# A change to a kernel

A Trainium2 kernel in raw Bass. Each change is traced through the code before it is run; then its result is given, and at the end why.

## The inputs

The reference program's inputs, by name, type and shape:

~~~text
x: float32 [2, 256, 512]
ctx_4096: float32 [2, 512, 512]
L0_attn_Wq: float32 [512, 4096]
L0_attn_bq: float32 [4096]
L0_attn_Wk: float32 [512, 4096]
L0_attn_bk: float32 [4096]
L0_attn_Wv: float32 [512, 4096]
L0_attn_bv: float32 [4096]
L0_attn_Wo: float32 [4096, 512]
L0_attn_bo: float32 [512]
L0_attn_gq: float32 [4096]
L0_attn_gk: float32 [4096]
L0_xattn_x1_scale: float32 [1]
L0_xattn_x1_zp: float32 [1]
L0_xattn_x2_scale: float32 [1]
L0_xattn_x2_zp: float32 [1]
L0_ffn_base_W: float32 [512, 512]
L0_ffn_base_b: float32 [512]
L0_ffn_router_W: float32 [15, 512]
L0_ffn_router_b: float32 [15]
L0_ffn_A: float32 [8, 16, 512]
L0_ffn_B: float32 [8, 512, 16]
L0_ffn_expert_map: int32 [15]
~~~

## The kernel

This version passes the check below. Parts that the changes do not touch are left out, as marked.

~~~python
from contextlib import ExitStack
import concourse.bass as bass
from concourse import mybir
F32 = mybir.dt.float32
F32R = mybir.dt.float32r
BF16 = mybir.dt.bfloat16
I32 = mybir.dt.int32
ALU = mybir.AluOpType
ACT = mybir.ActivationFunctionType
AX = mybir.AxisListType
P = 128
B, S, D = 2, 256, 512
T = B * S
NT = T // P
NC = D // P
SKV = 512
NH, DH = 32, 128
NP = NH // 2
NS = 2 * NH
PW = 2 * DH
INNER = NH * DH
NE, RK, NR = 8, 16, 15
RA = P + NR + 1
EPS_LN, EPS_RMS = 1e-5, 1e-6
ROUND = 12582912.0
WARM_UP = 10
MID = 128.0
QMIN, QMAX = 0.0, 255.0
U1 = 2 * NH
def decoder_layer(nc, x, ctx_t, wk, wq, wv, wo, bk, bq, bv, bo, gk, gq, qscal, ra_w, base_b, router_b, bm_w,
                  expert_map, out):
    st = ExitStack()
    with st:
        def sem(name):
            return st.enter_context(nc.semaphore(name))
        def bank(name, shape, dt=F32):
            return st.enter_context(nc.psum_tensor(name, shape, dt))
        base = (nc.sbuf_base + 63) // 64 * 64
        top = [base]
        def place(name, shape, dt, at=None):
            size = {F32: 4, F32R: 4, BF16: 2, I32: 4}[dt]
            for n in shape[1:]:
                size *= n
            if at is None:
                at = top[0]
                top[0] += (size + 31) // 32 * 32
            return nc.alloc_sbuf_tensor_at(name, shape, dt, offset=at), at
        def here(name, shape, dt, at=None):
            return place(name, shape, dt, at)[0]
        xnt_hi = here("xnt_hi", [P, NC, T], F32R)
        xnt_lo = here("xnt_lo", [P, NC, T], F32R)
        k_all, k_at = place("k_all", [P, NH, T], F32)
        q_all, q_at = place("q_all", [P, NH, T], F32)
        v_hi, vh_at = place("v_hi", [P, 2, NT, PW], F32R)
        v_lo, vl_at = place("v_lo", [P, 2, NT, PW], F32R)
        k_hi = here("k_hi", [P, T], F32R)
        k_lo = here("k_lo", [P, T], F32R)
        q_hi, qh_at = place("q_hi", [P, T], F32R)
        q_lo, ql_at = place("q_lo", [P, T], F32R)
        pt_hi, pt_at = place("pt_hi", [P, 2, S], F32R)
        pt_lo = here("pt_lo", [P, 2, S], F32R)
        o_hi = here("o_hi", [P, T], F32R)
        o_lo = here("o_lo", [P, T], F32R)
        wo_hi = here("wo_hi", [P, D], F32R)
        wo_lo = here("wo_lo", [P, D], F32R)
        raw, raw_at = place("raw", [P, 4, 512], F32)
        probs = here("probs", [P, 2, 2, S], F32, raw_at + 2 * 2048)
        w_hi = here("w_hi", [P, 2, NC * PW], F32R)
        w_lo = here("w_lo", [P, 2, NC * PW], F32R)
        ident = here("ident", [P, P], F32)
        ident_r = here("ident_r", [P, P], F32R)
        ident_b = here("ident_b", [P, P], BF16)
        ones = here("ones", [P, P], F32)
        bk_c = here("bk_c", [P, NH], F32)
        bq_c = here("bq_c", [P, NH], F32)
        bv_c = here("bv_c", [P, NH], F32)
        g_c = here("g_c", [P, NH], F32)
        gq_c = here("gq_c", [P, NH], F32)
        mhalf = here("mhalf", [P, NT], F32)
        ssq = here("ssq", [P, NT], F32)
        rk_t = here("rk_t", [P, NT], F32)
        rq_t = here("rq_t", [P, NT], F32)
        nmax = here("nmax", [P, 2, 2], F32)
        nbias = here("nbias", [P, 2, 2], F32)
        rsum = here("rsum", [P, 2, 2], F32)
        rinv = here("rinv", [P, 2, 2], F32)
        stats = here("stats", [P, NT, 6], F32)
        mv = here("mv", [P, NT, 2], F32)
        vare = here("vare", [P, NT], F32)
        rstd = here("rstd", [P, NT], F32)
        qs_b = here("qs_b", [P, 4], F32)
        qc = here("qc", [P, 8], F32)
        assert top[0] <= nc.sbuf_usable_end, (top[0], nc.sbuf_usable_end)
        half = NT * PW * 4
        acc_k = here("acc_k", [P, T], F32, vh_at + half)
        acc_q = here("acc_q", [P, T], F32, vh_at + half + 2048)
        rkb = here("rkb", [P, T], F32, vl_at + half)
        diag = here("diag", [P, NT, P], F32, vl_at + half + 2048)
        square = here("square", [P, 2, T], F32, pt_at)
        xin = here("xin", [P, NT, D], F32, q_at + (NH - NT) * T * 4)
        KS = T * 4
        ctx_f = here("ctx_f", [P, B * NC, SKV], F32, q_at)
        ctx_k = here("ctx_k", [P, B * NC, SKV], BF16, q_at + 8 * KS)
        xb = here("xb", [P, NT, D], F32, q_at + 12 * KS)
        xb_lo = here("xb_lo", [P, NT, D], F32R, q_at + 12 * KS)
        xb_hi = here("xb_hi", [P, NT, D], F32R, q_at + 16 * KS)
        bo_b = here("bo_b", [P, D], F32, q_at + 20 * KS)
        ctx_kept = nc.dram_tensor("ctx_kept", (P, B * NC, SKV), BF16, kind="Internal").ap()
        x_res = here("x_res", [P, NT, D], F32, k_at)
        rb_b = here("rb_b", [P, NR], F32, k_at + 12 * KS)
        em_i = here("em_i", [P, NR], I32, k_at + 12 * KS + 64)
        bb_b = here("bb_b", [P, D], F32, k_at + 14 * KS)
        bm_f = here("bm_f", [P, D], F32, k_at + 15 * KS)
        ra_f = here("ra_f", [P, NC * RA], F32, k_at + 16 * KS)
        ctx_q = here("ctx_q", [P, B * NC, SKV], BF16, k_at + 18 * KS)
        xn = here("xn", [P, NT, D], F32, q_at)
        q1 = here("q1", [P, NT, D], BF16, q_at + 4 * KS)
        q1t = here("q1t", [P, NT, NC, P], BF16, q_at + 6 * KS)
        corr = here("corr", [P, B, SKV], F32, q_at + 8 * KS)
        hw = here("hw", [P, NT, P], F32, q_at + 10 * KS)
        ones_b = here("ones_b", [P, P], BF16, q_at + 11 * KS)
        small_at = q_at + 12 * KS
        emf = here("emf", [P, NR], F32, small_at)
        onehot = here("onehot", [P, NE, NR], F32, small_at + 128)
        logit = here("logit", [P, NT, NR], F32, small_at + 1024)
        pr = here("pr", [P, NT, NR], F32, small_at + 1536)
        top8 = here("top8", [P, NT, 8], F32, small_at + 2048)
        cut = here("cut", [P, NT, NR], F32, small_at + 2304)
        kept = here("kept", [P, NT, NR], F32, small_at + 2560)
        spread = here("spread", [P, NT, NE, NR], F32, small_at + 3072)
        gate = here("gate", [P, NT, NE], F32, small_at + 5120)
        fsm = here("fsm", [P, 3 * NT], F32, small_at + 5376)
        cs = here("cs", [P, NT], F32, small_at + 5888)
        cm = here("cm", [P, NT], F32, small_at + 5952)
# ... lines 135 to 146 left out
        hwt_lo = here("hwt_lo", [P, NT, P], F32R, ql_at)
        acc = [bank(f"acc{t}", [P, D]) for t in range(NT)]
        p_v = bank("p_v", [P, 2, PW])
        p_s = bank("p_s", [P, 2, S])
# ... lines 151 to 207 left out
        chain = sem("chain")
# ... lines 209 to 236 left out
        low_rank_ready = sem("low_rank_ready")
        max_taken = sem("max_taken")
        router_exp_done = sem("router_exp_done")
        experts_marked = sem("experts_marked")
# ... lines 241 to 246 left out
        def last_halves():
            return [p_flat[NT - 1][:, 0:PW], acc[1][:, 0:PW]]
        def out_parts():
            whole = [(t, slice(0, D), p_flat[t]) for t in range(NT - 1)]
            return whole + [(NT - 1, slice(g * PW, (g + 1) * PW), half) for g, half in enumerate(last_halves())]
        def peeled(n, first, end):
            return isinstance(n, int) and first <= n < end
        def head(a, h):
            return a[:, bass.ds(h, 1), :].rearrange("p a t -> p (a t)")
        def column(a, h):
            return a[:, bass.ds(h, 1)]
        def parts(n):
            return [w[:, n, 0:NC * DH].rearrange("p (c n) -> p c n", c=NC) for w in (w_hi, w_lo)]
        def pair_parts(n):
            return [w[:, n, :].rearrange("p (c n) -> p c n", c=NC) for w in (w_hi, w_lo)]
        block = st.enter_context(nc.Block())
        @block.sync
        def _(sp):
# ... lines 265 to 270 left out
            def load_heads(w, i, before):
                for r in range(4):
                    sp.wait_ge(w_lo_dve, before + 4 * i + r - 3)
                    sp.dma_start(raw[:, r, :], w[bass.ds(4 * i + r, 1)].rearrange("a p n -> (a p) n")
                                 ).then_inc(w_landed[r], 16)
# ... lines 276 to 289 left out
            def load_wv(pair, c, n):
                sp.dma_start(raw[:, n, :], wv[bass.ds(2 * pair + c, 1)].rearrange("a p n -> (a p) n")
                             ).then_inc(w_landed[n], 16)
            def load_wo(h):
                sp.dma_start(raw[:, 1, :], wo[bass.ds(h, 1)].rearrange("a p n -> (a p) n")
                             ).then_inc(w_landed[1], 16)
# ... lines 296 to 298 left out
            def pair_loads(p):
                for j in range(3 if peeled(p, NP - 1, NP) else 4):
                    if peeled(p, 0, 1) and j < 2:
                        sp.wait_ge(w_lo_dve, U1 + 3 + j)
                    else:
                        sp.wait_ge(w_lo_pool, 4 * p + j - 1)
                    if j % 2:
                        load_wo(2 * p + j // 2)
                    else:
                        load_wv(p + 2, j // 2, 0)
# ... lines 309 to 317 left out
            sp.dma_start(bb_b[:], base_b.partition_broadcast(P)).then_inc(base_b_landed, 16)
            sp.dma_start(rb_b[:], router_b.partition_broadcast(P)).then_inc(router_b_landed, 16)
            sp.dma_start(em_i[:], expert_map.partition_broadcast(P)).then_inc(map_landed, 16)
            pair_loads(11)
# ... lines 322 to 332 left out
        def column_sums(pe, b):
            if b == 0:
                pe.wait_ge(ctx_back, 16)
                pe.wait_ge(ones_b_made, 1)
            for c in range(NC):
                mm = pe.matmul(p_flat[1 + b], ones_b[:], ctx_q[:, b * NC + c, :], start=(c == 0), stop=(c == NC - 1))
            mm.then_inc(col_sums_ready, 1)
        def add_column_part(pe, t):
            pe.wait_ge(linear_done, t + 1)
            pe.matmul(acc[t][:], ident[:], corr[:, t // 2, :], start=False, stop=True, skip_group_check=True)
        def transpose_q1(pe, t):
            pe.wait_ge(q1_done, t + 1)
            if t >= 2:
                pe.wait_ge(scaled_done, t - 1)
            for c in range(NC):
                mm = pe.transpose(p_flat[2 + t % 2].bitcast(BF16)[:, c * P:(c + 1) * P],
                                  q1[:, t, c * P:(c + 1) * P], ident_b[:])
            mm.then_inc(q1t_ready, 1)
        def quant_product(pe, t):
            pe.wait_ge(q1t_out, t + 1)
            for c in range(NC):
                pe.matmul(p_flat[t % 2], q1t[:, t, c, :], ctx_q[:, t // 2 * NC + c, :], start=(c == 0),
                          stop=(c == NC - 1))
            for c in range(NC):
                mm = pe.matmul(p_flat[2 + t % 2][:, 511:512], q1t[:, t, c, :], ones_b[:, 0:1],
                               start=(c == 0), stop=(c == NC - 1))
            mm.then_inc(product_ready, 1)
        def transpose_x3(pe, t):
            pe.wait_ge(x3_normed, t + 1)
            for c in range(NC):
                mm = pe.transpose(acc[t][:, c * P:(c + 1) * P], xn[:, t, c * P:(c + 1) * P], ident[:])
            mm.then_inc(x3t_ready, 1)
        def low_rank(pe, t):
# ... lines 366 to 370 left out
            tt = slice(t * P, (t + 1) * P)
            dst = acc[t][:, 0:RA]
            for c in range(NC):
                pe.matmul(dst, xnt_hi[:, c, tt], hi[:, c, :], start=(c == 0), stop=False)
# ... lines 375 to 393 left out
        def _(pe):
# ... lines 395 to 397 left out
            for t in range(NT):
                pe.wait_ge(ln_done, t + 1)
                for c in range(NC):
                    mm = pe.transpose(acc[t][:, c * P:(c + 1) * P], xin[:, t, c * P:(c + 1) * P], ident[:])
                mm.then_inc(xt_ready, 1)
            def project(i, r, before):
# ... lines 404 to 421 left out
            def sum_squares(sums, dst, n):
                pe.wait_ge(summed, n)
                for t in range(NT):
                    mm = pe.matmul(dst[:, t:t + 1], sums[:, t * P:(t + 1) * P], ones[:, 0:1],
                                   start=True, stop=True)
                mm.then_inc(ssq_ready, 1)
# ... lines 428 to 433 left out
            for r in range(4):
                pe.wait_ge(xb_lo_done, r + 1)
                for part in (xb_hi, xb_lo):
                    mm = pe.matmul(acc[r][:], ident_r[:], part[:, r, :], start=(part is xb_hi), stop=False,
                                   skip_group_check=True)
                mm.then_inc(xb_added, 1)
# ... lines 440 to 464 left out
            def transpose_probs(s, b):
                pe.wait_ge(p_normed, s + 1)
                for m in range(2):
                    for a in range(2):
                        mm = pe.transpose(p_t[:, m, a * P:(a + 1) * P],
                                          probs[:, b, a, m * P:(m + 1) * P], ident[:])
                mm.then_inc(pt_ready, 1)
# ... lines 472 to 486 left out
            def project_out(h, b, last):
# ... lines 488 to 495 left out
                for t in (2 * b, 2 * b + 1):
                    tt = slice(t * P, (t + 1) * P)
                    pe.matmul(acc[t][:], oh[:, tt], wh[:], start=False, stop=False, skip_group_check=True)
                    pe.matmul(acc[t][:], ol[:, tt], wh[:], start=False, stop=False, skip_group_check=True)
                    mm = pe.matmul(acc[t][:], oh[:, tt], wl[:], start=False, stop=last,
                                   skip_group_check=True)
                    if last:
# ... lines 503 to 579 left out
            for t in range(NT):
                mm = pe.transpose(acc[0][:, t * P:(t + 1) * P], hw[:, t, :], ident[:])
            mm.then_inc(hwt_ready, 1)
            base_out(pe, 3)
# ... lines 584 to 591 left out
        def _(act):
            def weights_hi(i, r, before, landed):
                u = before + 4 * i + r
                act.wait_ge(w_landed[r], 16 * (landed + i + 1))
                if not peeled(u, 0, 2):
                    act.wait_ge(proj_ready, u - 1)
                act.copy(w_hi[:, r % 2, 0:NC * DH], raw[:, r, :]).then_inc(w_hi_done, 1)
# ... lines 599 to 615 left out
            for t in range(NT):
                act.wait_ge(xt_ready, t + 1)
                act.copy(xnt_hi[:, :, t * P:(t + 1) * P], acc[t][:].rearrange("p (c n) -> p c n", c=NC)
                         ).then_inc(xt_hi, 1)
            weights_hi(0, 1, 0, 0)
# ... lines 621 to 641 left out
            def pair_weights_hi(n, buf, half_, landed):
                act.wait_ge(w_landed[n], 16 * (NH // 2 + landed))
                act.copy(w_hi[:, buf, half_ * 512:(half_ + 1) * 512], raw[:, n, :]).then_inc(w_hi_done, 1)
            def split_k_hi(h):
                act.copy(k_hi[:], head(k_all, h)).then_inc(kq_hi, 1)
            def split_q_hi(h):
                act.copy(q_hi[:], head(q_all, h)).then_inc(kq_hi, 1)
            def v_half_hi(pair, e, par):
                act.wait_ge(v_ready, 2 * pair + e + 1)
                act.copy(v_hi[:, par, 2 * e:2 * e + 2, :], p_v[:]).then_inc(v_hi_done, 1)
            def exps(h, b):
                s = 2 * h + b
                act.wait_ge(nb_done, s + 1)
                for a in range(2):
                    act.activation(probs[:, b, a, :], p_s[:, a, :], ACT.Exp, bias=nbias[:, b, a:a + 1],
                                   scale=rq_t[:, 2 * b + a:2 * b + a + 1], accum_out=rsum[:, b, a:a + 1]
                                   ).then_inc(exp_done, 1)
# ... lines 659 to 672 left out
            def column_part(b):
                act.wait_ge(col_sums_ready, b + 1)
                act.activation(corr[:, b, :], p_flat[1 + b], ACT.Identity, scale=qc[:, 3:4], bias=qc[:, 6:7]
                               ).then_inc(col_part_done, 1)
            def last_out_hi(b):
                act.wait_ge(pv_done, NS - 1 + b)
                cols = slice(b * S, (b + 1) * S)
                act.activation(o_last_hi[:, cols], (p_o[:] if b == 0 else p_flat[0])[:, cols], ACT.Identity,
                               bias=bv_c[:, NH - 1:NH]).then_inc(o_hi_done, 1)
# ... lines 682 to 731 left out
            def linear(t):
                act.wait_ge(coef_ready, t // 2 + 1)
                act.activation(xn[:, t, :], acc[t][:], ACT.Identity, scale=cs[:, t:t + 1], bias=cb[:, t:t + 1]
                               ).then_inc(linear_done, 1)
            def q1_out(t):
                act.wait_ge(q1t_ready, t + 1)
                act.copy(q1t[:, t, :, :].rearrange("p c n -> p (c n)"), p_flat[2 + t % 2].bitcast(BF16)[:, 0:D]
                         ).then_inc(q1t_out, 1)
            def scaled(t):
                act.wait_ge(product_ready, t + 1)
                act.activation(rsd[:, t:t + 1], p_flat[2 + t % 2][:, 511:512], ACT.Copy, scale=qc[:, 5:6]
                               ).then_inc(row_part_done, 1)
                act.wait_ge(row_part_done, t + 1)
                act.activation(xn[:, t, :], p_flat[t % 2], ACT.Identity, scale=qc[:, 2:3], bias=rsd[:, t:t + 1]
                               ).then_inc(scaled_done, 1)
            def normalise(t):
                act.wait_ge(coef_ready, 3 + t)
                act.activation(xn[:, t, :], x_res[:, t, :], ACT.Identity, scale=rstd[:, t:t + 1],
                               bias=cb[:, t:t + 1]).then_inc(x3_normed, 1)
            def x3_hi(t):
                act.wait_ge(x3t_ready, t + 1)
                act.copy(xnt_hi[:, :, t * P:(t + 1) * P], acc[t][:].rearrange("p (c n) -> p c n", c=NC)
                         ).then_inc(x3_hi_done, 1)
            for t in (0, 1):
                linear(t)
            for t in (0, 1):
                q1_out(t)
            for t in (2, 3):
                linear(t)
            for t in (0, 1):
                scaled(t)
            for t in (2, 3):
                q1_out(t)
            normalise(0)
            scaled(2)
            x3_hi(0)
            normalise(1)
            scaled(3)
            x3_hi(1)
            normalise(2)
            normalise(3)
            x3_hi(2)
            x3_hi(3)
            act.wait_ge(max_taken, 1)
            act.activation(pr[:], logit[:], ACT.Exp).then_inc(router_exp_done, 1)
            act.wait_ge(hwt_ready, 1)
            act.copy(hwt_hi[:].rearrange("p t n -> p (t n)"), acc[0][:]).then_inc(hwt_hi_done, 1)
        @block.gpsimd
        def _(pool):
            made = sem("made")
            pool.memset(ident[:], 0.0).then_inc(made, 1)
            pool.memset(mhalf[:], -0.5).then_inc(made, 1)
            pool.memset(ones[:], 1.0).then_inc(made, 1)
            pool.memset(acc_k[:], 0.0).then_inc(made, 1)
            pool.memset(acc_q[:], 0.0).then_inc(made, 1)
            pool.wait_ge(made, 5)
            pool.affine_select(out=ident[:], in_=ident[:], compare_op=ALU.not_equal, fill=1.0, base=0,
                               pattern=[[-1, P]], channel_multiplier=1).then_inc(consts_made, 1)
            for t in range(NT):
                pool.wait_ge(ln_var, t + 1)
                pool.tensor_tensor(rstd[:, t:t + 1], vare[:, t:t + 1], mhalf[:, t:t + 1], ALU.pow
                                   ).then_inc(ln_rstd, 1)
            pool.wait_ge(consts_made, 1)
            pool.tensor_copy(ident_b[:], ident[:]).then_inc(consts_made, 1)
            def add_square(i, r, before, sums):
                u = before + 4 * i + r
                pool.wait_ge(squared, u + 1)
                if not peeled(u, 0, 1):
                    pool.wait_ge(summed, u)
                pool.tensor_tensor(sums[:], sums[:], square[:, r % 2, :], ALU.add).then_inc(summed, 1)
            for r in range(4):
                add_square(0, r, 0, acc_k)
            with pool.Fori(1, NH // 4) as i:
                for r in range(4):
                    add_square(i, r, 0, acc_k)
            pool.wait_ge(ssq_out, 1)
            pool.tensor_tensor(rk_t[:], ssq[:], mhalf[:], ALU.pow).then_inc(rms_done, 1)
            for r in range(4):
                add_square(0, r, NH, acc_q)
            with pool.Fori(1, NH // 4) as i:
                for r in range(4):
                    add_square(i, r, NH, acc_q)
            def chunk_lo(dst, hi, slot, n):
                pool.wait_ge(w_hi_done, U1 + n + 1)
                pool.tensor_tensor(dst, raw[:, slot, :], hi, ALU.subtract).then_inc(w_lo_pool, 1)
            def pair_chunk_lo(buf, half_, slot, n):
                cols = slice(half_ * 512, (half_ + 1) * 512)
                chunk_lo(w_lo[:, buf, cols], w_hi[:, buf, cols], slot, n)
            def split_kq_lo(h):
                pool.wait_ge(kq_hi, 2 * h + 1)
                pool.tensor_tensor(k_lo[:], head(k_all, h), k_hi[:], ALU.subtract).then_inc(kq_lo, 1)
                pool.wait_ge(kq_hi, 2 * h + 2)
                pool.tensor_tensor(q_lo[:], head(q_all, h), q_hi[:], ALU.subtract).then_inc(kq_lo, 1)
            pool.wait_ge(ssq_out, 2)
            pool.tensor_tensor(rq_t[:], ssq[:], mhalf[:], ALU.pow).then_inc(rms_done, 1)
            def mark_experts():
                pool.wait_ge(map_landed, 16)
                pool.tensor_copy(emf[:], em_i[:]).then_inc(made, 1)
                pool.wait_ge(made, 6)
                for e in range(NE):
                    ins = pool.tensor_scalar(onehot[:, e, :], emf[:], float(e), None, ALU.is_equal)
                ins.then_inc(experts_marked, 1)
            def split_low_rank():
                pool.wait_ge(rab_hi_done, 1)
                pool.tensor_tensor(ra_lo[:], ra_f[:], ra_hi[:], ALU.subtract).then_inc(rab_lo_done, 1)
                pool.wait_ge(rab_hi_done, 2)
                pool.tensor_tensor(bm_lo[:], bm_f[:], bm_hi[:], ALU.subtract).then_inc(rab_lo_done, 1)
            def pair(p, par, last=False):
                for j in range(4):
                    h = 2 * p + j // 2
                    if j % 2 == 0 and not (last and j == 2):
                        split_kq_lo(h + 1)
                    if last and j == 3:
                        split_low_rank()
                        break
                    if last and j == 2:
                        pool.wait_ge(wo_last_hi_done, 1)
                        pool.tensor_tensor(wo_last_lo[:], wo_last_f[:], wo_last_hi[:], ALU.subtract
                                           ).then_inc(wo_last_done, 1)
                    if j % 2:
                        chunk_lo(wo_lo[:], wo_hi[:], 1, 4 + 4 * p + j)
                    else:
                        pair_chunk_lo(par, j // 2, 0, 4 + 4 * p + j)
                    if peeled(p, NP - 5, NP - 4) and j == 0:
                        pool.memset(ones_b[:], 1.0).then_inc(ones_b_made, 1)
            pair(0, 0)
            with pool.Fori(0, (NP - 6) // 2) as i:
                pair(2 * i + 1, 1)
                pair(2 * i + 2, 0)
            for p in range(NP - 5, NP - 1):
                pair(p, p % 2)
            pair(NP - 1, 1, last=True)
            for g in range(2):
                pool.wait_ge(var_ready, g + 1)
                pool.tensor_tensor(rstd[:, 2 * g:2 * g + 2], vare[:, 2 * g:2 * g + 2], mhalf[:, 0:2], ALU.pow
                                   ).then_inc(rstd_ready, 1)
            mark_experts()
            for t in range(NT):
                pool.wait_ge(var_ready, 3 + t)
                pool.tensor_tensor(rstd[:, t:t + 1], vare[:, t:t + 1], mhalf[:, 0:1], ALU.pow).then_inc(rstd_ready, 1)
            pool.wait_ge(base_b_landed, 16)
            pool.wait_ge(x3_normed, NT)
            for t in range(NT):
                pool.tensor_tensor(x_res[:, t, :], x_res[:, t, :], bb_b[:], ALU.add).then_inc(base_b_added, 1)
        @block.vector
        def _(dve):
            links = 0
            def link(ins):
                nonlocal links
                links += 1
                ins.then_inc(chain, 1)
                dve.wait_ge(chain, links)
            def later(ins):
                nonlocal links
                links += 1
                ins.then_inc(chain, 1)
                return links
            def done(n):
                dve.wait_ge(chain, n)
            def x_stats(t):
                dve.wait_ge(x_landed[t], 16)
                return later(dve.bn_stats(stats[:, t, :], xin[:, t, :]))
            def aggregate(t, n):
                done(n)
                return later(dve.bn_aggr(mv[:, t, :], stats[:, t, :]))
            def x_variance(t, n):
                done(n)
                dve.tensor_scalar(vare[:, t:t + 1], mv[:, t, 1:2], EPS_LN, None, ALU.add).then_inc(ln_var, 1)
            def normalise_x(t):
                dve.wait_ge(ln_rstd, t + 1)
                dve.tensor_scalar(xin[:, t, :], xin[:, t, :], mv[:, t, 0:1], rstd[:, t:t + 1],
                                  ALU.subtract, ALU.mult).then_inc(ln_done, 1)
            st0 = x_stats(0)
            st1 = x_stats(1)
            ag0 = aggregate(0, st0)
            st2 = x_stats(2)
            x_variance(0, ag0)
            ag1 = aggregate(1, st1)
            st3 = x_stats(3)
            x_variance(1, ag1)
            ag2 = aggregate(2, st2)
            normalise_x(0)
            x_variance(2, ag2)
            ag3 = aggregate(3, st3)
            normalise_x(1)
            x_variance(3, ag3)
            normalise_x(2)
            normalise_x(3)
            def weights_lo(i, r, before):
                dve.wait_ge(w_hi_done, before + 4 * i + r + 1)
                n = r % 2
                dve.tensor_tensor(w_lo[:, n, 0:NC * DH], raw[:, r, :], w_hi[:, n, 0:NC * DH], ALU.subtract
                                  ).then_inc(w_lo_dve, 1)
            def norm_k(i, r):
                h = 4 * i + r
                dve.scalar_tensor_tensor(out=head(k_all, h), in0=head(k_all, h), scalar=column(g_c, h),
                                         in1=rkb[:], op0=ALU.mult, op1=ALU.mult).then_inc(k_normed, 1)
            weights_lo(0, 0, 0)
            for t in range(NT):
                dve.wait_ge(xt_hi, t + 1)
                tt = slice(t * P, (t + 1) * P)
                dve.tensor_tensor(xnt_lo[:, :, tt], acc[t][:].rearrange("p (c n) -> p c n", c=NC),
                                  xnt_hi[:, :, tt], ALU.subtract).then_inc(xt_lo, 1)
            for r in range(1, 4):
                weights_lo(0, r, 0)
            dve.wait_ge(const_landed, 16 * 5)
            link(dve.scalar_tensor_tensor(out=g_c[:], in0=g_c[:], scalar=float(DH) ** -0.5, in1=gq_c[:],
                                          op0=ALU.mult, op1=ALU.mult))
            def quant_constants():
                dve.wait_ge(qs_landed, 16)
                dve.reciprocal(qc[:, 0:1], qs_b[:, 0:1])
                dve.reciprocal(qc[:, 1:2], qs_b[:, 2:3])
                dve.tensor_tensor(qc[:, 2:3], qs_b[:, 0:1], qs_b[:, 2:3], ALU.mult)
                dve.tensor_scalar(qc[:, 3:4], qs_b[:, 1:2], -1.0, MID, ALU.mult, ALU.add)
                link(dve.tensor_scalar(qc[:, 4:5], qs_b[:, 3:4], -1.0, MID, ALU.mult, ALU.add))
                link(dve.tensor_tensor(qc[:, 3:4], qc[:, 3:4], qc[:, 2:3], ALU.mult))
                dve.tensor_tensor(qc[:, 5:6], qc[:, 4:5], qc[:, 2:3], ALU.mult)
                link(dve.scalar_tensor_tensor(out=qc[:, 6:7], in0=qc[:, 4:5], scalar=float(D), in1=qc[:, 3:4],
                                              op0=ALU.mult, op1=ALU.mult))
            def quantise_ctx(g, step):
                n = slice(2 * g, 2 * g + 2)
                c = ctx_f[:, n, :]
                if step == 0:
                    dve.wait_ge(ctx_landed[g], 16)
                    dve.tensor_scalar(c, c, qc[:, 1:2], qs_b[:, 3:4], ALU.mult, ALU.add).then_inc(ctx_step, 1)
                elif step == 1:
                    dve.wait_ge(ctx_step, 2 * g + 1)
                    dve.tensor_scalar(c, c, QMIN, QMAX, ALU.max, ALU.min).then_inc(ctx_step, 1)
                else:
                    dve.wait_ge(ctx_step, 2 * g + 2)
                    dve.tensor_scalar(ctx_k[:, n, :], c, ROUND, ROUND + MID, ALU.add, ALU.subtract
                                      ).then_inc(ctx_quantised, 1)
            def split_x(t, step):
                if step == 0:
                    dve.wait_ge(x_bo_landed, 16 * (NT + 1))
                    dve.tensor_tensor(xb[:, t, :], xb[:, t, :], bo_b[:], ALU.add).then_inc(xb_step, 1)
                elif step == 1:
                    dve.wait_ge(xb_step, 2 * t + 1)
                    dve.tensor_copy(xb_hi[:, t, :], xb[:, t, :]).then_inc(xb_step, 1)
                else:
                    dve.wait_ge(xb_step, 2 * t + 2)
                    dve.tensor_tensor(xb_lo[:, t, :], xb[:, t, :], xb_hi[:, t, :], ALU.subtract
                                      ).then_inc(xb_lo_done, 1)
            for i in range(1, NH // 4):
# ... lines 976 to 985 left out
            def mean_squares(src, n):
                dve.wait_ge(ssq_ready, n)
                dve.tensor_scalar(ssq[:], src[:, 0:NT], 1.0 / INNER, EPS_RMS, ALU.mult, ALU.add
                                  ).then_inc(ssq_out, 1)
            for r in range(3):
# ... lines 991 to 994 left out
            for t in range(NT):
                dve.tensor_scalar(diag[:, t, :], ident[:], rk_t[:, t:t + 1], None, ALU.mult).then_inc(diag_made, 1)
            weights_lo(1, 0, NH)
            dve.wait_ge(rkb_ready, 1)
            link(dve.tensor_copy(rkb[:], p_flat[1]))
            normed = 0
            for u in range(5, NH):
# ... lines 1002 to 1006 left out
            def slot_max(h, b):
                s = 2 * h + b
                dve.wait_ge(scores_ready, s + 1)
                dve.tensor_reduce(nmax[:, b, :], p_s[:], AX.X, ALU.max, negate=True).then_inc(max_done, 1)
                dve.wait_ge(max_done, s + 1)
                dve.tensor_tensor(nbias[:, b, :], nmax[:, b, :], rq_t[:, 2 * b:2 * b + 2], ALU.mult
                                  ).then_inc(nb_done, 1)
            def slot_norm(h, b):
                s = 2 * h + b
                dve.wait_ge(exp_done, 2 * s + 2)
                dve.reciprocal(rinv[:, b, :], rsum[:, b, :]).then_inc(rinv_done, 1)
                dve.wait_ge(rinv_done, s + 1)
                dve.tensor_scalar(probs[:, b, 0, :], probs[:, b, 0, :], rinv[:, b, 0:1], None, ALU.mult)
                dve.tensor_scalar(probs[:, b, 1, :], probs[:, b, 1, :], rinv[:, b, 1:2], None, ALU.mult
                                  ).then_inc(p_normed, 1)
            def v_half_lo(pair, e, par):
                dve.wait_ge(v_hi_done, 2 * pair + e + 1)
                dve.tensor_tensor(v_lo[:, par, 2 * e:2 * e + 2, :], p_v[:], v_hi[:, par, 2 * e:2 * e + 2, :],
                                  ALU.subtract).then_inc(v_lo_done, 1)
            def out_lo(h):
                dve.wait_ge(o_hi_done, h + 1)
                dve.scalar_tensor_tensor(out=o_lo[:], in0=p_o[:], scalar=column(bv_c, h), in1=o_hi[:],
                                         op0=ALU.add, op1=ALU.subtract).then_inc(o_lo_done, 1)
            def first_pairs_lo(n):
                dve.wait_ge(w_hi_done, U1 + n + 1)
                cols = slice(n % 2 * 512, n % 2 * 512 + 512)
                dve.tensor_tensor(w_lo[:, n // 2, cols], raw[:, n % 2, :], w_hi[:, n // 2, cols], ALU.subtract
                                  ).then_inc(w_lo_dve, 1)
            first_pairs_lo(0)
            first_pairs_lo(1)
            dve.wait_ge(kq_hi, 2)
            dve.tensor_tensor(k_lo[:], k_all[:, 0, :], k_hi[:], ALU.subtract).then_inc(kq_lo, 1)
            dve.tensor_tensor(q_lo[:], q_all[:, 0, :], q_hi[:], ALU.subtract).then_inc(kq_lo, 1)
            first_pairs_lo(2)
            v_half_lo(0, 0, 0)
# ... lines 1042 to 1047 left out
            def last_out_lo(b):
                dve.wait_ge(o_hi_done, NH + b)
                cols = slice(b * S, (b + 1) * S)
                dve.scalar_tensor_tensor(out=o_last_lo[:, cols], in0=(p_o[:] if b == 0 else p_flat[0])[:, cols],
                                         scalar=bv_c[:, NH - 1:NH], in1=o_last_hi[:, cols], op0=ALU.add,
                                         op1=ALU.subtract).then_inc(o_lo_done, 1)
            def pair(p, par, last=False):
                for j in range(4):
# ... lines 1056 to 1060 left out
                        out_lo(h - 1)
                    if not end:
                        slot_max(h + b, 1 - b)
                    if end:
                        last_out_lo(0)
                    dve.wait_ge(pt_hi_done, s + 1)
                    dve.tensor_tensor(pt_lo[:], p_t[:], pt_hi[:], ALU.subtract).then_inc(pt_lo_done, 1)
                    if not end:
                        slot_norm(h + b, 1 - b)
                    if b == 1 and not last:
                        v_half_lo(p + 1, j // 2, 1 - par)
            pair(0, 0)
            with dve.Fori(0, (NP - 6) // 2) as i:
                pair(2 * i + 1, 1)
                pair(2 * i + 2, 0)
            for p in range(NP - 5, NP - 1):
                pair(p, p % 2)
            pair(NP - 1, 1, last=True)
            def pair_stats(g):
                for t in (2 * g, 2 * g + 1):
                    dve.wait_ge(x1_ready, t + 1)
                    n = later(dve.bn_stats(stats[:, t, :], acc[t][:]))
                return n
            def pair_variance(g, n):
                t0 = 2 * g
                done(n)
                later(dve.bn_aggr(mv[:, t0, :], stats[:, t0, :]))
                done(later(dve.bn_aggr(mv[:, t0 + 1, :], stats[:, t0 + 1, :])))
                dve.tensor_scalar(vare[:, t0:t0 + 2], mv[:, t0:t0 + 2, 1], EPS_LN, None, ALU.add
                                  ).then_inc(var_ready, 1)
            def pair_coefficients(g):
                a = slice(2 * g, 2 * g + 2)
                dve.wait_ge(rstd_ready, g + 1)
                link(dve.tensor_scalar(cs[:, a], rstd[:, a], qc[:, 0:1], None, ALU.mult))
                link(dve.tensor_tensor(cm[:, a], mv[:, a, 0], cs[:, a], ALU.mult))
                dve.tensor_scalar(cb[:, a], cm[:, a], -1.0, qs_b[:, 1:2], ALU.mult, ALU.add).then_inc(coef_ready, 1)
            def quantise(t0):
                n = [0, 0]
                for k in range(2):
                    t = t0 + k
                    dve.wait_ge(linear_done, t + 1)
                    n[k] = later(dve.tensor_scalar(xn[:, t, :], xn[:, t, :], QMIN, QMAX, ALU.max, ALU.min))
                    if k == 1:
                        done(n[0])
                        dve.tensor_scalar(q1[:, t0, :], xn[:, t0, :], ROUND, ROUND + MID, ALU.add, ALU.subtract
                                          ).then_inc(q1_done, 1)
                done(n[1])
                dve.tensor_scalar(q1[:, t0 + 1, :], xn[:, t0 + 1, :], ROUND, ROUND + MID, ALU.add, ALU.subtract
                                  ).then_inc(q1_done, 1)
            def second_sum(t):
                dve.wait_ge(scaled_done, t + 1)
                dve.tensor_tensor(x_res[:, t, :], acc[t][:], xn[:, t, :], ALU.add).then_inc(x2_done, 1)
            def stats3(t):
                dve.wait_ge(x2_done, t + 1)
                return later(dve.bn_stats(stats[:, t, :], x_res[:, t, :]))
            def variance3(t, n):
                done(n)
                link(dve.bn_aggr(mv[:, t, :], stats[:, t, :]))
                dve.tensor_scalar(vare[:, t:t + 1], mv[:, t, 1:2], EPS_LN, None, ALU.add).then_inc(var_ready, 1)
            def bias3(t):
                dve.wait_ge(rstd_ready, 3 + t)
                dve.scalar_tensor_tensor(out=cb[:, t:t + 1], in0=mv[:, t, 0:1], scalar=-1.0,
                                         in1=rstd[:, t:t + 1], op0=ALU.mult, op1=ALU.mult).then_inc(coef_ready, 1)
            def x3_lo(t):
                dve.wait_ge(x3_hi_done, t + 1)
                tt = slice(t * P, (t + 1) * P)
                dve.tensor_tensor(xnt_lo[:, :, tt], acc[t][:].rearrange("p (c n) -> p c n", c=NC),
                                  xnt_hi[:, :, tt], ALU.subtract).then_inc(x3_lo_done, 1)
            n = pair_stats(0)
            last_out_lo(1)
            pair_variance(0, n)
            pair_coefficients(0)
            n = pair_stats(1)
            pair_variance(1, n)
            quantise(0)
            pair_coefficients(1)
            quantise(2)
            second_sum(0)
            n0 = stats3(0)
            second_sum(1)
            variance3(0, n0)
            n1 = stats3(1)
            bias3(0)
            variance3(1, n1)
            bias3(1)
            second_sum(2)
            x3_lo(0)
            n2 = stats3(2)
            x3_lo(1)
            variance3(2, n2)
            second_sum(3)
            n3 = stats3(3)
            bias3(2)
            variance3(3, n3)
            bias3(3)
            x3_lo(2)
            x3_lo(3)
            dve.wait_ge(router_b_landed, 16)
            for t in range(NT):
                dve.wait_ge(low_rank_ready, t + 1)
                n = later(dve.tensor_tensor(logit[:, t, :], acc[t][:, P:P + NR], rb_b[:], ALU.add))
            done(n)
            def wide(a):
                return a.unsqueeze(2).to_broadcast([P, NT, NR])
            link(dve.tensor_reduce(fsm[:, 0:NT], logit[:], AX.X, ALU.max))
            dve.tensor_tensor(logit[:], logit[:], wide(fsm[:, 0:NT]), ALU.subtract).then_inc(max_taken, 1)
            dve.wait_ge(router_exp_done, 1)
            link(dve.tensor_reduce(fsm[:, NT:2 * NT], pr[:], AX.X, ALU.add))
            link(dve.reciprocal(fsm[:, 2 * NT:3 * NT], fsm[:, NT:2 * NT]))
            link(dve.tensor_tensor(pr[:], pr[:], wide(fsm[:, 2 * NT:3 * NT]), ALU.mult))
            for t in range(NT):
                n = later(dve.max(out=top8[:, t, :], in_=pr[:, t, :]))
            done(n)
            for t in range(NT):
                n = later(dve.match_replace(out=cut[:, t, :], in_to_replace=top8[:, t, :], in_values=pr[:, t, :],
                                            imm_value=-1.0))
            done(n)
            link(dve.scalar_tensor_tensor(out=kept[:], in0=cut[:], scalar=0.0, in1=pr[:],
                                          op0=ALU.is_lt, op1=ALU.mult))
            dve.wait_ge(experts_marked, 1)
            for t in range(NT):
                n = later(dve.tensor_tensor(spread[:, t, :, :], kept[:, t, :].unsqueeze(1).to_broadcast([P, NE, NR]),
                                            onehot[:], ALU.mult))
            done(n)
            link(dve.tensor_reduce(gate[:], spread[:], AX.X, ALU.add))
            for t in range(NT):
                ins = dve.scalar_tensor_tensor(out=hw[:, t, :].rearrange("p (e r) -> p e r", e=NE),
                                               in0=acc[t][:, 0:P].rearrange("p (e r) -> p e r", e=NE), scalar=2.0,
                                               in1=gate[:, t, :].unsqueeze(2).to_broadcast([P, NE, RK]),
                                               op0=ALU.mult, op1=ALU.mult)
            ins.then_inc(hw_done, 1)
            dve.wait_ge(hwt_hi_done, 1)
            dve.tensor_tensor(hwt_lo[:].rearrange("p t n -> p (t n)"), acc[0][:],
                              hwt_hi[:].rearrange("p t n -> p (t n)"), ALU.subtract).then_inc(hwt_lo_done, 1)
            for n, (t, cols, y) in enumerate(out_parts()):
                dve.wait_ge(base_b_added, t + 1)
                dve.wait_ge(y_ready, n + 1)
                dve.tensor_tensor(xn[:, t, cols], y, x_res[:, t, cols], ALU.add
                                  ).then_inc(out_done, 1)
def kernel(**inputs):
    import numpy as np
    from concourse import bacc
    from concourse.bass_utils import run_bass_kernel_spmd
    a = {k: np.asarray(v) for k, v in inputs.items()}
    def per_head(w):
        return np.ascontiguousarray(w.reshape(NC, P, NH, DH).transpose(2, 1, 0, 3)).reshape(NH, P, NC * DH)
    def per_pair(w):
        n = w.shape[1] // PW
        t = w.reshape(2, 2, P, n, PW).transpose(3, 0, 2, 1, 4)
        return np.ascontiguousarray(t).reshape(2 * n, P, 2 * PW)
    def columns(v):
        return np.ascontiguousarray(v.reshape(NH, DH).T)
    wv_base = np.concatenate([a["L0_attn_Wv"], a["L0_ffn_base_W"].T], axis=1)
    a_r = np.concatenate([a["L0_ffn_A"].reshape(NE * RK, D), a["L0_ffn_router_W"],
                          np.zeros((1, D), np.float32)], axis=0)
    arrays = {
        "in_x": a["x"].reshape(NT, P, D),
        "in_ctx": np.ascontiguousarray(a["ctx_4096"].reshape(B * NC, P, SKV).transpose(1, 0, 2)),
        "in_wk": per_head(a["L0_attn_Wk"]),
        "in_wq": per_head(a["L0_attn_Wq"]),
        "in_wv": per_pair(wv_base),
        "in_wo": a["L0_attn_Wo"].reshape(NH, DH, D),
        "in_bk": columns(a["L0_attn_bk"]),
        "in_bq": columns(a["L0_attn_bq"]),
        "in_bv": columns(a["L0_attn_bv"]),
        "in_bo": a["L0_attn_bo"],
        "in_gk": columns(a["L0_attn_gk"]),
        "in_gq": columns(a["L0_attn_gq"]),
        "in_qs": np.concatenate([a["L0_xattn_x1_scale"], a["L0_xattn_x1_zp"], a["L0_xattn_x2_scale"],
                                 a["L0_xattn_x2_zp"]]),
        "in_ra": np.ascontiguousarray(a_r.T.reshape(NC, P, RA).transpose(1, 0, 2)).reshape(P, NC * RA),
        "in_bb": a["L0_ffn_base_b"],
        "in_rb": a["L0_ffn_router_b"],
        "in_bm": np.ascontiguousarray(a["L0_ffn_B"].transpose(0, 2, 1)).reshape(NE * RK, D),
        "in_em": a["L0_ffn_expert_map"],
    }
    nc = bacc.Bacc("TRN2", target_bir_lowering=False, num_devices=1)
    args = [nc.dram_tensor(k, v.shape, mybir.dt.from_np(v.dtype), kind="ExternalInput").ap()
            for k, v in arrays.items()]
    y = nc.dram_tensor("out_y", (NT, P, D), F32, kind="ExternalOutput").ap()
    decoder_layer(nc, *args, y)
    r = run_bass_kernel_spmd(nc, [arrays], core_ids=[0])
    return r.results[0]["out_y"].reshape(B, S, D)
~~~

## The check

Each version is built for the chip and then run in the instruction-level simulator with its race detector on. The run must end, and the outputs must be finite and agree with the reference within bounds. A version can fail by a data race, a semaphore race, a deadlock, NaN or inf, wrong values, a read of memory that it has not written, or a refusal by the build. The simulator fills memory that was never written with NaN and refuses most reads of bytes that still belong to an earlier tile.

## Change 1, to the kernel above

~~~diff
--- before.py
+++ after.py
@@ -27,6 +27,7 @@
 MID = 128.0
 QMIN, QMAX = 0.0, 255.0
 U1 = 2 * NH
+TAKEN = -3.0e38
 def decoder_layer(nc, x, ctx_t, wk, wq, wv, wo, bk, bq, bv, bo, gk, gq, qscal, ra_w, base_b, router_b, bm_w,
                   expert_map, out):
     st = ExitStack()
@@ -829,7 +830,7 @@
                 pool.tensor_copy(emf[:], em_i[:]).then_inc(made, 1)
                 pool.wait_ge(made, 6)
                 for e in range(NE):
-                    ins = pool.tensor_scalar(onehot[:, e, :], emf[:], float(e), None, ALU.is_equal)
+                    ins = pool.tensor_scalar(onehot[:, e, :], emf[:], float(e), 2.0, ALU.is_equal, ALU.mult)
                 ins.then_inc(experts_marked, 1)
             def split_low_rank():
                 pool.wait_ge(rab_hi_done, 1)
@@ -1158,34 +1159,28 @@
             dve.wait_ge(router_b_landed, 16)
             for t in range(NT):
                 dve.wait_ge(low_rank_ready, t + 1)
-                n = later(dve.tensor_tensor(logit[:, t, :], acc[t][:, P:P + NR], rb_b[:], ALU.add))
+                link(dve.tensor_tensor(logit[:, t, :], acc[t][:, P:P + NR], rb_b[:], ALU.add))
+                link(dve.max(out=top8[:, t, :], in_=logit[:, t, :]))
+                n = later(dve.match_replace(out=cut[:, t, :], in_to_replace=top8[:, t, :], in_values=logit[:, t, :],
+                                            imm_value=TAKEN))
             done(n)
-            def wide(a):
-                return a.unsqueeze(2).to_broadcast([P, NT, NR])
-            link(dve.tensor_reduce(fsm[:, 0:NT], logit[:], AX.X, ALU.max))
-            dve.tensor_tensor(logit[:], logit[:], wide(fsm[:, 0:NT]), ALU.subtract).then_inc(max_taken, 1)
+            dve.tensor_tensor(logit[:], logit[:], top8[:, :, 0:1].to_broadcast([P, NT, NR]), ALU.subtract
+                              ).then_inc(max_taken, 1)
             dve.wait_ge(router_exp_done, 1)
-            link(dve.tensor_reduce(fsm[:, NT:2 * NT], pr[:], AX.X, ALU.add))
-            link(dve.reciprocal(fsm[:, 2 * NT:3 * NT], fsm[:, NT:2 * NT]))
-            link(dve.tensor_tensor(pr[:], pr[:], wide(fsm[:, 2 * NT:3 * NT]), ALU.mult))
-            for t in range(NT):
-                n = later(dve.max(out=top8[:, t, :], in_=pr[:, t, :]))
-            done(n)
-            for t in range(NT):
-                n = later(dve.match_replace(out=cut[:, t, :], in_to_replace=top8[:, t, :], in_values=pr[:, t, :],
-                                            imm_value=-1.0))
-            done(n)
-            link(dve.scalar_tensor_tensor(out=kept[:], in0=cut[:], scalar=0.0, in1=pr[:],
+            link(dve.scalar_tensor_tensor(out=kept[:], in0=cut[:], scalar=TAKEN / 2, in1=pr[:],
                                           op0=ALU.is_lt, op1=ALU.mult))
+            later(dve.tensor_reduce(fsm[:, NT:2 * NT], pr[:], AX.X, ALU.add))
             dve.wait_ge(experts_marked, 1)
             for t in range(NT):
                 n = later(dve.tensor_tensor(spread[:, t, :, :], kept[:, t, :].unsqueeze(1).to_broadcast([P, NE, NR]),
                                             onehot[:], ALU.mult))
             done(n)
+            later(dve.reciprocal(fsm[:, 2 * NT:3 * NT], fsm[:, NT:2 * NT]))
             link(dve.tensor_reduce(gate[:], spread[:], AX.X, ALU.add))
             for t in range(NT):
                 ins = dve.scalar_tensor_tensor(out=hw[:, t, :].rearrange("p (e r) -> p e r", e=NE),
-                                               in0=acc[t][:, 0:P].rearrange("p (e r) -> p e r", e=NE), scalar=2.0,
+                                               in0=acc[t][:, 0:P].rearrange("p (e r) -> p e r", e=NE),
+                                               scalar=fsm[:, 2 * NT + t:2 * NT + t + 1],
                                                in1=gate[:, t, :].unsqueeze(2).to_broadcast([P, NE, RK]),
                                                op0=ALU.mult, op1=ALU.mult)
             ins.then_inc(hw_done, 1)
~~~

### Trace

1. The diff, hunk by hunk.
- Constant `TAKEN = -3.0e38` is added.
- Pool's `onehot` gains a second stage, `2.0` with `ALU.mult`.
- The DVE logit loop takes `max` and `match_replace` per t, on `logit` instead of `pr`; it writes `top8` and `cut` with fill `TAKEN`.
- The max reduction into `fsm[:, 0:NT]` and the helper `wide` go; the subtraction uses `top8[:, :, 0:1]`.
- After `router_exp_done`, the normalisation of `pr` and the old top-8 loops go. `kept` compares with `TAKEN / 2`. The sum goes to `fsm[:, 4:8]` with `later`.
- The reciprocal into `fsm[:, 8:12]` moves after the spread wait.
- `hw` takes a pointer scalar `fsm[:, 8+t:9+t]` in place of 2.0.

2. Pool `onehot`. `emf[:]` compared with `float(e)` gives 0 or 1, and mult by 2.0 gives 0 or 2. Both scalars are immediates, the operands are SBUF F32, and the positional order (two scalars, two ops) is the one DVE uses in `EPS_RMS, ALU.mult, ALU.add`. Pool touches no PSUM. `emf` is ordered by `pool.wait_ge(made, 6)`: five initial memsets plus the copy make 6. `experts_marked` is still raised once, by the last of eight. Each Pool instruction reads and writes the same partitions, so the Trainium skill's GPSIMD warning about partitions of another core does not bite within the loop. Only `spread` reads `onehot` in the printed lines.

3. Logit loop, t=0. Let chain stand at L. `low_rank_ready >= 1` orders the PSUM read of `acc[0][:, 128:143]`. The add is link L+1 and is waited for; `max` reads `logit[:, 0, :]`, writes `top8[:, 0, :]`, L+2, waited for; `match_replace` reads both, L+3, not waited for. At t=1 the add writes another row of `logit`, so it does not touch what the pending replace reads; its wait for L+4 also covers L+3. At t=3 the values are L+10, L+11, L+12, and n = L+12. `done(n)` waits for L+12. All increments of `chain` printed come from DVE, and n equals the total number issued, so the wait can only be met when all have completed. No same-engine read is left to program order.

4. Do the earlier writes of `top8` and `cut` hit live bytes? `small_at` is q_at+12*KS, inside the old `xb`/`xb_lo` range. `logit`, in the same range, was already written at this point of the program. The PE reads of `xb_lo` belong to the residual matmuls with `start=(part is xb_hi)`, which precede `project_out` into the same acc banks, and DVE has since waited for `x1_ready`. In bytes, `top8` is 2048 to 2176, `cut` 2304 to 2544, `kept` 2560 to 2800, `spread` 3072 to 4992, `gate` from 5120, `fsm` 5376 to 5424. There is no overlap between them.

5. Bank conflict? DVE now sits between its reads of acc[0] and acc[1] for longer, while PE fills later banks. The logit read of acc[t] remains behind `low_rank_ready` t+1; the PE reuse of acc[0] is the `hwt` transposes. The start of that block is left out, but `hw_done` still comes from the last `hw` instruction, whose place is unchanged. Which bank `base_out` uses is partly left out. The change moves no PSUM access ahead of its wait.

6. Subtraction in place. `top8[:, :, 0:1]` has shape [128, 4, 1], broadcast to [128, 4, 15], step 0 in the last dimension. It overwrites `logit` after `done(n)`, so all four replaces have read it. It raises `max_taken` to 1; ACT waits on that and writes `pr`. Is `top8[..., 0]` really the largest? The Trainium skill does not say how Max8 orders its results. Any top-8 entry subtracted cancels in exp divided by the sum, so the ratio is the same apart from exponent range. The value does not decide correctness.

7. Does the selection match? Previously `cut` held -1 where one of eight probabilities stood, tested `< 0`. Logits may be negative, so a test against 0 would be wrong, but the threshold is -1.5e38 and the fill -3e38. The latter is within fp32 range (about 3.4e38), so it is finite. Normal logits are far above -1.5e38. Exp and division are monotone, so the top eight of 15 agree, near-ties aside. `cut` is never used in a sum, only in `ALU.is_lt`.

8. After the exp. `router_exp_done >= 1` orders `pr` and, through ACT's own wait on `max_taken`, also the unchained subtraction. `kept` is linked. The sum is `later`, value K. Four spreads are K+1 to K+4, and `done(n)` waits for K+4, which with every increment from this queue needs K as well. The reciprocal therefore reads a finished `fsm[:, 4:8]`. It is `later` K+5; the gate reduction is `link` K+6, and that wait covers K+5. Each `hw` thus reads a finished `fsm[:, 8+t:9+t]`. This matters because the skill's VectorE page warns that a `[P,1]` scalar operand read without a semaphore is stale; here the K+6 wait closes it.

9. Arithmetic. Gate is now 2 times the sum of unnormalised kept exps per expert. `hw` = acc * (1/sum) * gate = acc * 2 * (normalised gate). The old value was acc * 2.0 * gate. They are equal up to rounding. The sum covers all 15 entries of `pr`, not the kept eight, as before. It is positive: with the largest subtracted, one term is 1. No zero division occurs.

10. Operand legality of `hw`: in0 PSUM, in1 SBUF, scalar a [P,1] F32 column in SBUF; `out_lo` has the same kind with `column(bv_c, h)`. Only one tensor comes from PSUM. All start at partition 0, so the different-quadrant hazard does not arise. `max` and `match_replace` keep their shapes [128, 15] and [128, 8].

11. Removed pieces. `fsm[:, 0:NT]` is no longer written; its only printed reader was the removed `wide(fsm[:, 0:NT])`. Removed links change only the Python count `links`, which later waits follow. No other engine's wait depended on removed increments; `max_taken`, `router_exp_done`, `experts_marked` and `hw_done` each keep one increment. PE does not wait on `chain` in printed lines, so no cycle is added.

12. Weighing. No fault was found. The riskiest new access is the pointer scalar `fsm[:, 2 * NT + t:2 * NT + t + 1]`, closed by `link(dve.tensor_reduce(gate[:], ...))`, whose wait includes the reciprocal. The remaining doubt is near-tie selection and the partly omitted PE blocks. The forecast is a pass.

Verdict before the run: it passes the check (chance of passing: 92 in 100).

### Result

The version passed the check. It also gave the right result on a Trainium2 chip.

## Why change 1 passed

A near version failed with a data race:

~~~text
RaceCondition: Single-core race (core 0)
READ(spread_124) without proper synchronization with prior op WRITE(spread_124) which is DVE instruction #675, but this READ is only synchronized with DVE instructions through #674.
Prior Instruction I-4541 : DVE TensorTensor wait:S[experts_marked]>=1 out=[dt.float32@spread_124_set:[[480, 128], [1, 120]]] in=[dt.float32@kept_123_set:[[60, 128], [0, 8], [1, 15]], dt.float32@onehot_118_set:[[120, 128], [1, 120]]] op=AluOpType.mult  update:S[chain]++1
[cut]
~~~

From that version to this one:

~~~diff
--- before.py
+++ after.py
@@ -1170,10 +1170,10 @@
             link(dve.scalar_tensor_tensor(out=kept[:], in0=cut[:], scalar=TAKEN / 2, in1=pr[:],
                                           op0=ALU.is_lt, op1=ALU.mult))
-            total = later(dve.tensor_reduce(fsm[:, NT:2 * NT], pr[:], AX.X, ALU.add))
+            later(dve.tensor_reduce(fsm[:, NT:2 * NT], pr[:], AX.X, ALU.add))
             dve.wait_ge(experts_marked, 1)
             for t in range(NT):
                 n = later(dve.tensor_tensor(spread[:, t, :, :], kept[:, t, :].unsqueeze(1).to_broadcast([P, NE, NR]),
                                             onehot[:], ALU.mult))
-            done(total)
+            done(n)
             later(dve.reciprocal(fsm[:, 2 * NT:3 * NT], fsm[:, NT:2 * NT]))
             link(dve.tensor_reduce(gate[:], spread[:], AX.X, ALU.add))
~~~

The easiest place to break was the read of `spread` by `link(dve.tensor_reduce(gate[:], spread[:], AX.X, ALU.add))`. With the sum at chain value K, the four spread products raise K+1 to K+4. `done(n)` waits for K+4, so it covers all four products and the earlier sum that `dve.reciprocal` reads.

The near version had `done(total)`, a wait for K only. That protected `fsm[:, NT:2 * NT]` but left all four products open. The message says this: the prior op is the product into `spread_124`, DVE #675, while the read is synchronized only through #674. The sum as #674 and the gate reduction as the reader are likely; the printed message does not name either.

The deciding rule comes from the message and the VectorE page together: issue order on the Vector engine does not make a read after a write safe, so a semaphore wait must reach the last producer, or an explicit drain must stand between. The reciprocal between them is `later`, which adds no wait. The next link, K+6, comes after the gate reduction and therefore protects only the `hw` reads of `gate` and of the reciprocal. The chip run of the passing version was right; the near version on a chip is not run.

The trace in hindsight. The forecast was right. Step 8 decided it with the recount K, K+1 to K+4, K+5, K+6, which holds. It credits `done(n)` only with the sum that the reciprocal reads, though, and never names the gate reduction's read of `spread`. Its stated reason would also hold with `done(total)`, the near version's fault. Step 12 ranks the `fsm` scalar as riskiest, and that access is closed by the K+6 wait. Step 5 rested partly on left-out `base_out` and PE lines; the pass settles that doubt for the simulator's race check, and the chip result was right in the run made. The near-tie doubt of step 7 is settled only for the inputs tested.

To carry over. When deferred DVE waits are regrouped and a new instruction is slipped between producers and their reader, check that the wait value reaches the last producer of every buffer read afterwards, not just that of the newly added reader.
